# A change to a kernel

A Trainium2 kernel in raw Bass. Each change is traced through the code before it is run; then its result is given, and at the end why.

## The inputs

From the reference program:

~~~python
kernel_name = 'mk_seq_preln_d2_jaxref_r8_31c526'
~~~

The reference program's inputs, by name, type and shape:

~~~text
L0_attn_x: float32 [2, 1024, 128]
L0_attn_Wq: float32 [128, 128]
L0_attn_bq: float32 [128]
L0_attn_Wk: float32 [128, 128]
L0_attn_bk: float32 [128]
L0_attn_Wv: float32 [128, 128]
L0_attn_bv: float32 [128]
L0_attn_Wo: float32 [128, 128]
L0_attn_bo: float32 [128]
L0_ffn_w_gate: float32 [352, 128]
L0_ffn_w_up: float32 [352, 128]
L0_ffn_w_down: float32 [128, 352]
L1_attn_log_A: float32 [128, 32]
L1_attn_B_w: float32 [32, 128]
L1_attn_B_b: float32 [32]
L1_attn_C_w: float32 [32, 128]
L1_attn_C_b: float32 [32]
L1_attn_D_skip: float32 [128]
L1_attn_dt_w: float32 [128, 128]
L1_attn_dt_b: float32 [128]
L1_ffn_gate_w: float32 [128, 8]
L1_ffn_w1: float32 [8, 128, 512]
L1_ffn_b1: float32 [8, 512]
L1_ffn_w2: float32 [8, 512, 128]
L1_ffn_b2: float32 [8, 128]
~~~

## The kernel

This version passes the check below. Parts that the changes do not touch are left out, as marked.

~~~python
from contextlib import ExitStack
import numpy as np
import concourse.bass as bass
from concourse import mybir
F32 = mybir.dt.float32
BF16 = mybir.dt.bfloat16
F32R = mybir.dt.float32r
I32 = mybir.dt.int32
ALU = mybir.AluOpType
ACT = mybir.ActivationFunctionType
AX = mybir.AxisListType
P = 128
BATCH = 2
SEQ = 1024
TOKENS = BATCH * SEQ
D = 128
TILES = TOKENS // P
BANK = 512
CHUNKS = TOKENS // BANK
EPS = 1e-5
HEADS = 16
HD = D // HEADS
QUAD = 4
PASSES = BATCH * HEADS // QUAD
# ... lines 25 to 28 left out
ROWS = 96
ATT_SCALE = 1.0 / float(np.sqrt(np.float32(HD)))
# ... lines 31 to 36 left out
BELOW = float(np.nextafter(np.float32(1.0), np.float32(0.0)))
# ... lines 38 to 40 left out
PAIRS = TILES // 2
FFN = 352
PEEL = 12
RING = 4
QB = 16
NSTATE = 32
ROUNDS = NSTATE // RING
TURNED_FROM = 3
EXPERTS = 8
# ... lines 50 to 56 stand in the diff
def build_kernel(nc, i, out):
    ctx = ExitStack()
    def sb(name, shape, dt=F32):
        return ctx.enter_context(nc.sbuf_tensor(name, shape, dt))
    def sem(name):
        return ctx.enter_context(nc.semaphore(name))
    with ctx:
        ps = ctx.enter_context(nc.psum_tensor("ps", [P, 8, BANK], F32))
        x = sb("x", [P, TILES, D])
        xc = sb("xc", [P, TILES, D])
        sq = sb("sq", [P, TILES, D])
        xt = sb("xt", [P, TOKENS])
        ident = sb("ident", [P, P])
        stat = sb("stat", [P, 4, TILES])
# ... lines 71 to 76 stand in the diff
        wd_t = sb("wd_t", [P, 3, D])
        wdt = sb("wdt", [P, D])
        wbc = sb("wbc", [P, 2, D])
# ... lines 80 to 83 left out
        wgate = sb("wgate", [P, EXPERTS])
        b1r = sb("b1r", [EXPERTS * HT, P])
        b2 = sb("b2", [EXPERTS, D])
        tri = sb("tri", [P, EXPERTS, EXPERTS])
        ssm_t = sb("ssm_t", [P, 3, D])
        b1t = sb("b1t", [P, EXPERTS * (HT + 1)])
        first = sb("first", [P, EXPERTS])
        phase = ExitStack()
        def sb(name, shape, dt=F32):
            return phase.enter_context(nc.sbuf_tensor(name, shape, dt))
        w4 = sb("w4", [P, 4, D])
        perm = sb("perm", [P, 2, P])
        cos = sb("cos", [P, SEQ])
        sin = sb("sin", [P, SEQ])
        rot = sb("rot", [P, 2, 3, BANK])
# ... lines 99 to 104 stand in the diff
        prob = sb("prob", [P, 8, BANK])
        vq = [sb(f"vq{n}", [P, KT, QUAD, VW]) for n in range(SETS)]
        v = sb("v", [P, PASSES, KT, QC])
# ... lines 108 to 119 left out
        den = sb("den", [P, BATCH, HEADS * SEQ // P])
        rden = sq[:].rearrange("p (b t) c -> p b (t c)", b=BATCH)
# ... lines 122 to 132 left out
        cbr = sb("cbr", [P, RING, SEQ])
        abar = sb("abar", [P, RING, SEQ])
        hst = sb("hst", [P, RING, SEQ])
        hc = sb("hc", [P, RING, SEQ])
        dtx = sb("dtx", [P, TOKENS])
        ln_u = sb("ln_u", [P, SEQ])
        a_neg = sb("a_neg", [P, NSTATE])
        dt = sb("dt", [P, TOKENS])
        zt = sb("zt", [P, TOKENS])
# ... lines 142 to 144 left out
        dtxt = sb("dtxt", [P, BATCH, KT, D])
        bt = sb("bt", [P, BATCH, KT, NSTATE])
# ... lines 147 to 154 left out
        w12_h2, w12_l2 = (sb(w, [P, 2, HIDDEN], F32R) for w in ("w12_h2", "w12_l2"))
        over("over_hc", 2 * RING * SEQ - 2 * TOKENS - 4 * HIDDEN)
        comb_t = sb("comb_t", [EXPERTS, TOKENS])
        over("over_ln_u_a_neg", SEQ + NSTATE)
        gate = sb("gate", [P, 2, TOKENS])
# ... lines 160 to 163 left out
        over("over_bt", BATCH * KT * NSTATE)
        w12_h, w12_l = ([sb(f"{w}{n}", [P, 2, HIDDEN], F32R) for n in range(2)] + [late] for w, late in (("w12_h", w12_h2), ("w12_l", w12_l2)))
        lg = sb("lg", [P, TILES, EXPERTS])
        key = sb("key", [P, 2, TILES, EXPERTS])
        is01 = sb("is01", [P, 2, TILES, EXPERTS])
        top = sb("top", [P, 8, TILES])
        comb = sb("comb", [P, TILES, EXPERTS])
# ... lines 171 to 174 left out
        c_dram = nc.dram_tensor("c_dram", (EXPERTS, TOKENS), F32, kind="Internal").ap()
# ... lines 176 to 201 left out
        s_fill = sem("s_fill")
# ... lines 203 to 229 left out
        s_quant = sem("s_quant")
# ... lines 231 to 242 left out
        s_dtw = sem("s_dtw")
        s_zps = sem("s_zps")
# ... lines 245 to 250 stand in the diff
        s_bp2 = sem("s_bp2")
        s_bp3 = sem("s_bp3")
        s_rest3 = sem("s_rest3")
        s_bc = sem("s_bc")
# ... lines 255 to 262 left out
        s_c_out = [sem(f"s_c_out{n}") for n in range(BATCH)]
        s_c = [sem(f"s_c{n}") for n in range(RING)]
        s_dbx = sem("s_dbx")
        s_scan = sem("s_scan")
        s_hc = sem("s_hc")
        s_y3 = sem("s_y3")
        s_selb = sem("s_selb")
        s_lgps = sem("s_lgps")
        s_diff = sem("s_diff")
        s_ediff = sem("s_ediff")
        s_comb = sem("s_comb")
        s_combt_ps = sem("s_combt_ps")
        s_combt = sem("s_combt")
# ... lines 276 to 278 left out
        s_moe = sem("s_moe")
# ... lines 280 to 282 left out
        s_w_h = sem("s_w_h")
        s_w_l = sem("s_w_l")
# ... lines 285 to 288 left out
        s_gate = [sem(f"s_gate{n}") for n in range(2)]
# ... lines 290 to 292 left out
        count = {"dve": 0, "pool": 0}
        def dve_step(ins):
            count["dve"] += 1
            ins.then_inc(s_v1, 1)
            nc.vector.wait_ge(s_v1, count["dve"])
        def pool_step(ins):
            count["pool"] += 1
            ins.then_inc(s_p1, 1)
            nc.gpsimd.wait_ge(s_p1, count["pool"])
        def bc(ap2, n):
            return ap2.unsqueeze(2).to_broadcast([ap2.shape[0], ap2.shape[1], n])
        PIECES = ((0, 0), (0, 1), (1, 1), (1, 0), (2, 0), (2, 1), (3, 0), (3, 1))
        def part(u, n):
# ... lines 306 to 311 stand in the diff
            return m >= TURNED_FROM and (m % 3 != 0 if 12 <= m < NSTATE else m % 4 != 2)
        def unit_of(m):
# ... lines 314 to 319 stand in the diff
        BT_BANK, BACK_BANK = (6, 4), (4, 5, 0, 1)
        Z_BANK, B_BANK, C_BANK = (3, 3, 4, 6), (2, 2, 7, 4), (1, 0, 5, 7)
        def norm_dve_a(k, h, between=None):
            a, b = h * TILES // 2, (h + 1) * TILES // 2
            dve_step(nc.vector.tensor_reduce(stat[:, 0, a:b], x[:, a:b, :], AX.X, ALU.add))
# ... lines 325 to 328 left out
            nc.vector.scalar_tensor_tensor(xc[:, a:b, :], bc(stat[:, 0, a:b], D), -1.0 / D, x[:, a:b, :],
                                           ALU.mult, ALU.add).then_inc(s_centred, 1)
        def norm_dve_var(k, h):
            a, b = h * TILES // 2, (h + 1) * TILES // 2
            nc.vector.wait_ge(s_squared, 2 * k + h + 1 - 2 * (k >= 2))
            nc.vector.tensor_reduce(stat[:, 2, a:b], sq[:, a:b, :], AX.X, ALU.add).then_inc(s_var, 1)
        def norm_dve_scale(k, h):
            a, b = h * TILES // 2, (h + 1) * TILES // 2
# ... lines 337 to 341 left out
        def norm_dve_mean(k, h):
            a, b = h * TILES // 2, (h + 1) * TILES // 2
            dve_step(nc.vector.tensor_reduce(stat[:, 0, a:b], x[:, a:b, :], AX.X, ALU.add))
            nc.vector.tensor_scalar(stat[:, 1, a:b], stat[:, 0, a:b], -1.0 / D, None, ALU.mult).then_inc(s_centred, 1)
        def norm_act(k, h):
            a, b = h * TILES // 2, (h + 1) * TILES // 2
# ... lines 348 to 354 left out
        def spread_act(k, h):
            a, b = h * TILES // 2, (h + 1) * TILES // 2
# ... lines 357 to 364 left out
        def scale_act(k, h):
            a, b = h * TILES // 2, (h + 1) * TILES // 2
# ... lines 367 to 373 left out
        def norm_pool(k, h):
            a, b = h * TILES // 2, (h + 1) * TILES // 2
# ... lines 376 to 379 left out
            pool_step(nc.gpsimd.tensor_scalar(stat[:, 3, a:b], stat[:, 2, a:b], 1.0 / D, EPS, ALU.mult, ALU.add))
            ins = nc.gpsimd.tensor_tensor(stat[:, 3, a:b], stat[:, 3, a:b], expo[:, a:b], ALU.pow)
            if (k, h) in ((1, 1), (2, 0)):
                pool_step(ins)
                ins = nc.gpsimd.tensor_tensor(stat[:, 0, a:b], stat[:, 1, a:b], stat[:, 3, a:b], ALU.mult)
# ... lines 385 to 402 left out
        HID_PIECE = (2, 4, 5, 6)
# ... lines 404 to 407 left out
        def quant(n, src, dst, ready, free=None, scaled=None, rounded=None, before_last=None):
# ... lines 409 to 412 left out
            if n >= 2:
                nc.vector.wait_ge(s_quant, n - 1)
# ... lines 415 to 430 left out
            nc.vector.tensor_tensor(blocks(dst), blocks(q), bc(blk[:, 1], QB), ALU.mult).then_inc(s_quant, 1)
# ... lines 432 to 438 left out
        def _(sp):
# ... lines 440 to 450 left out
            for b, t in (("bv", bv_all), ("bo", bo_all)):
                sp.dma_start(t[:], i["L0_attn_" + b].rearrange("(o c) -> o c", o=1).to_broadcast([P, D])).then_inc(s_const, 16)
            def fill_set(n):
                for k, t in enumerate((qs[n], ks[n])):
                    sp.dma_start(t[PROD:ROWS].rearrange("n f (a h) t -> n (f a) (h t)", h=2), fill[:, k]).then_inc(s_set[n], 16)
# ... lines 456 to 482 left out
            def store_parts(u, groups):
# ... lines 484 to 486 left out
                for g in groups:
                    sp.dma_start(dst[4 * (c // 2) + g, c % 2].rearrange("n c t -> c n t"),
                                 part_rows(u, slice(QC * g, QC * g + QC))).then_inc(s_parts_out[u], 16)
            def load_heads(it, p, f):
                for h in range(QUAD):
                    q, k = (t[bass.ds(it, 1), f].rearrange("o n (d h) t -> (o n d) h t", h=QUAD)[0:2 * HD, h]
                            for t in (q_dram, k_dram))
                    sp.dma_start(km[p][32 * h:32 * h + 32, f], k.unsqueeze(0).to_broadcast([2, 2 * HD, BANK])).then_inc(s_qm[p], 16)
                    for a in range(2):
                        sp.dma_start(qm[p][32 * h + 16 * a:32 * h + 16 * a + 16, f],
                                     q[HD * a:HD * a + HD].unsqueeze(0).to_broadcast([2, HD, BANK])).then_inc(s_qm[p], 16)
            def load_q(it, p, f, done):
                sp.dma_start(qs[p][0:PROD, f], q_dram[bass.ds(it, 1), f].rearrange(
                    "o n (d h) t -> (o n d) (h t)", h=QUAD).unsqueeze(1).to_broadcast([PARTS * HD, PARTS, QUAD * BANK])).then_inc(done, 16)
# ... lines 501 to 518 left out
            sp.wait_ge(s_fill, 1)
# ... lines 520 to 570 left out
            def load_denominators(b):
# ... lines 572 to 575 left out
                sp.dma_start(rden[STORED[b], b], r_dram[b, 0:heads].unsqueeze(1).to_broadcast([heads, HD, SEQ])).then_inc(s_num, 16)
# ... lines 577 to 593 left out
            def load_expert(e, p):
                sp.dma_start(w12[p][:, 0], i["L1_ffn_w1"][bass.ds(e, 1)].rearrange("o c h -> c (o h)")).then_inc(s_w12[p], 16)
                sp.dma_start(w12[p][:, 1].rearrange("p (t c) -> p t c", c=D),
                             i["L1_ffn_w2"][bass.ds(e, 1)].rearrange("o (t p) c -> p (o t) c", p=P)).then_inc(s_w12[p], 16)
            def load_gate(e, p):
                sp.dma_start(gate[:, p], c_dram[bass.ds(e, 1)].to_broadcast([P, TOKENS])).then_inc(s_gate[p], 16)
# ... lines 600 to 639 stand in the diff
                    next_expert(e + 2)
            ov = out.rearrange("b (t p) c -> p (b t) c", p=P)
            for c in range(CHUNKS):
# ... lines 643 to 646 left out
        def _(pool):
            nc.gpsimd.memset(zero[:], 0.0)
            nc.gpsimd.memset(none_b[:], 0.0)
# ... lines 650 to 655 stand in the diff
            pool.wait_ge(s_rstd, 2)
            for n in range(SETS):
                ins = nc.gpsimd.memset(vq[n][:], 1.0)
            pool_step(ins)
            def third_part(u):
# ... lines 661 to 663 left out
                nc.gpsimd.tensor_tensor(part(u, 2), rest[:, b], part(u, 1), ALU.subtract).then_inc(s_part3, 1)
            for u in range(2 * CHUNKS):
# ... lines 666 to 669 left out
                nc.gpsimd.tensor_tensor(rest[:, b], rot[:, b, 2], part(u, 0), ALU.subtract).then_inc(s_rest, 1)
# ... lines 671 to 691 left out
            def outflow(m):
                pool.wait_ge(s_scan, m + 1)
                pool.wait_ge(s_c[m % RING], 16 * (m // RING + 1))
                if m >= RING:
                    pool.wait_ge(s_y3, m - RING + 1)
                nc.gpsimd.tensor_tensor(hc[:, m % RING], hst[:, m % RING], cbr[:, m % RING], ALU.mult).then_inc(s_hc, 1)
            def upper_weights(e):
# ... lines 699 to 702 left out
                nc.gpsimd.tensor_tensor(w12_h[e % 3][:], w12[p], zero[:].unsqueeze(2).to_broadcast([P, 2, HIDDEN]),
                                        ALU.subtract).then_inc(s_w_h, 1)
            def lower_weights(e):
                p = e % 2
                pool.wait_ge(s_w_h, e + 1)
                nc.gpsimd.tensor_tensor(w12_l[e % 3][:], w12[p], w12_h[e % 3][:].bitcast(F32), ALU.subtract).then_inc(s_w_l, 1)
            pool.wait_ge(s_normed, 6)
            for m in range(BATCH * NSTATE - 1):
# ... lines 711 to 713 left out
                if m == 22:
                    lower_weights(0)
                if m == 41:
                    norm_pool(3, 0)
            upper_weights(1)
            lower_weights(1)
            pool.wait_ge(s_hc, BATCH * NSTATE)
# ... lines 721 to 726 stand in the diff
        @block.scalar
        def _(act):
# ... lines 729 to 750 left out
            def one_pass(it, first, earlier, between={}):
                for s in range(STEPS):
                    if s in between:
                        between[s]()
                    for j in range(4):
# ... lines 756 to 759 left out
                        nc.scalar.activation(prob[:, n % 8], ps[:, 4 + (first + n) % 3], ACT.Exp,
# ... lines 761 to 796 left out
            def evacuated(p):
                g, m = divmod(p, 2)
                w = slice(m * 2 * FFN, (m + 1) * 2 * FFN)
# ... lines 800 to 824 left out
            def z_projected(c):
                w = slice(c * BANK, (c + 1) * BANK)
                act.wait_ge(s_zps, 3 * c + 1)
                nc.scalar.activation(zt[:, w], ps[:, Z_BANK[c]], ACT.Identity, bias=cols[:, 0:1]).then_inc(s_z, 1)
# ... lines 829 to 831 left out
            def softplus_exp(b):
                w = slice(b * SEQ, (b + 1) * SEQ)
                act.wait_ge(s_z, 2 * (b + 1))
                nc.scalar.activation(dt[:, w], zt[:, w], ACT.Abs).then_inc(s_e, 1)
                act.wait_ge(s_e, 2 * b + 1)
                nc.scalar.activation(dt[:, w], dt[:, w], ACT.Exp, scale=-1.0).then_inc(s_e, 1)
            def first_parts(b):
                w = slice(b * SEQ, (b + 1) * SEQ)
# ... lines 840 to 850 stand in the diff
                nc.scalar.activation(bcp[64:P, w], bc32[64:P, 0, w], ACT.Copy).then_inc(s_bp2, 1)
            def factors(m):
                b, n = divmod(m, NSTATE)
                if m >= RING:
                    act.wait_ge(s_scan, m - RING + 1)
                nc.scalar.activation(abar[:, m % RING], dt[:, b * SEQ:(b + 1) * SEQ], ACT.Exp,
# ... lines 857 to 865 left out
            def skipped(b):
                w = slice(b * SEQ, (b + 1) * SEQ)
                act.wait_ge(s_dt, 2 * b + 1)
                nc.scalar.activation(zt[:, w], xt[:, w], ACT.Copy, scale=cols[:, 3:4]).then_inc(s_skip, 1)
# ... lines 870 to 881 left out
            nc.scalar.activation(b1t[:], ps[:, 0, 3 * D:3 * D + EXPERTS * (HT + 1)], ACT.Copy).then_inc(s_dtw, 1)
# ... lines 883 to 892 left out
            nc.scalar.activation(a_neg[:], log_a[:], ACT.Exp).then_inc(s_a, 1)
# ... lines 894 to 897 left out
            second_parts(0)
            act.wait_ge(s_a, 2)
            act.wait_ge(s_dt, 1)
# ... lines 901 to 915 left out
            z_projected(3)
            softplus_exp(1)
# ... lines 918 to 926 stand in the diff
                                     ACT.Copy).then_inc(s_combt, 1)
            for m in range(5, BATCH * NSTATE):
                if turned(m):
                    scaled(m)
# ... lines 931 to 944 stand in the diff
                if m == 22:
                    turned_b(1)
                if m == 41:
                    norm_act(3, 0)
# ... lines 949 to 956 stand in the diff
                act.wait_ge(s_l2, m + 1)
                for h in range(HT):
# ... lines 959 to 963 left out
                    if h % 2:
                        act.wait_ge(s_gelu, HT * (m + 1) + h + 1)
                        nc.scalar.activation(act_h[:, m % 2, h - 1:h + 1], act_t[:, m % 2, h - 1:h + 1],
# ... lines 967 to 980 stand in the diff
        def _(dve):
            nc.vector.memset(ps[:, 7], 0.0).then_inc(s_o, 1)
# ... lines 983 to 991 left out
            def values(g):
                b, k0 = divmod(4 * g, KT)
                dve.wait_ge(s_v_ps, g + 1)
                for j in range(4):
                    ins = nc.vector.tensor_tensor(v[:, 4 * b:4 * b + 4, k0 + j, :],
                                                  ps[:, g, j * P:(j + 1) * P].rearrange("p (q c) -> p q c", c=QC),
                                                  bv_all[:].rearrange("p (q c) -> p q c", c=QC), ALU.add)
                ins.then_inc(s_v, 1)
            for u in range(2 * CHUNKS):
# ... lines 1001 to 1009 left out
                nc.vector.scalar_tensor_tensor(rot[:, b, 0], ps[:, 4 + 2 * b], bperm[:, 0, kind:kind + 1],
                                               cos[:, t0:t0 + BANK], ALU.add, ALU.mult)
                ins = nc.vector.scalar_tensor_tensor(rot[:, b, 1], ps[:, 5 + 2 * b], bperm[:, 1, kind:kind + 1],
                                                     sin[:, t0:t0 + BANK], ALU.add, ALU.mult)
                ins.then_inc(s_rope_read, 1)
                dve.wait_ge(s_rope_read, u + 1)
                nc.vector.tensor_tensor(rot[:, b, 2], rot[:, b, 0], rot[:, b, 1], ALU.add).then_inc(s_rope, 1)
# ... lines 1017 to 1020 left out
            def maxima(it):
                whole = isinstance(it, int) and it == 0
                for half in range(2):
# ... lines 1024 to 1043 left out
                    nc.vector.tensor_tensor(nmax_p[:, 16:32], nmax[:, half], nmax_p[:, 0:16], ALU.subtract).then_inc(s_mstep, 1)
# ... lines 1045 to 1053 left out
            def add_bias(b):
                for g in (2 * b, 2 * b + 1):
                    ins = nc.vector.tensor_tensor(x[:, 4 * g:4 * g + 4, :], x[:, 4 * g:4 * g + 4, :],
# ... lines 1057 to 1062 left out
            def divide_late(half):
# ... lines 1064 to 1070 left out
                else:
                    dve.wait_ge(s_o, 2 * PASSES)
                    dve_step(nc.vector.transpose(turned, o_sb[:, 0, :]))
                dve_step(nc.vector.reciprocal(cells[:, :, HD], cells[:, :, HD]))
                dve_step(nc.vector.tensor_tensor(cells[:, :, 0:HD], cells[:, :, 0:HD], bc(cells[:, :, HD], HD), ALU.mult))
                nc.vector.transpose(late[:, half * BANK:(half + 1) * BANK], turned).then_inc(s_late, 1)
            def attention_out(b):
                for g in (2 * b, 2 * b + 1):
                    dve.wait_ge(s_y, g + 1)
                    nc.vector.tensor_tensor(x[:, 4 * g:4 * g + 4, :], x[:, 4 * g:4 * g + 4, :],
                                            ps[:, 4 * b + g % 2, :].rearrange("p (t c) -> p t c", c=D), ALU.add).then_inc(s_res, 1)
# ... lines 1082 to 1096 left out
            def hidden(g, halfway=None, multiplied=None, **order):
                for m in range(2):
# ... lines 1099 to 1101 left out
                    w = slice(m * 2 * FFN, (m + 1) * 2 * FFN)
# ... lines 1103 to 1107 left out
                quant(HID_PIECE[g], hid[:, g % 2], hid_q[:, g % 2], (s_hid, 2 * g + 2), **order)
            def down(g):
                dve.wait_ge(s_down, g + 1)
                nc.vector.tensor_tensor(x[:, 4 * g:4 * g + 4, :], x[:, 4 * g:4 * g + 4, :],
                                        ps[:, 7].rearrange("p (t c) -> p t c", c=D), ALU.add).then_inc(s_res, 1)
# ... lines 1113 to 1123 left out
            def bc_projected(c):
                w = slice(c * BANK, (c + 1) * BANK)
                for n in range(1 + c // 2):
                    dve.wait_ge(s_zps, 3 * c + n + 2)
                    nc.vector.tensor_scalar(bc32[:, n, w], ps[:, (B_BANK, C_BANK)[n][c]], cols[:, 1 + n:2 + n], None, ALU.add).then_inc(s_bc, 1)
# ... lines 1129 to 1135 stand in the diff
                nc.vector.tensor_tensor(bc32[64:P, 0, w], bc32[64:P, 0, w], bcp[64:P, w], ALU.subtract).then_inc(s_rest3, 1)
# ... lines 1137 to 1148 stand in the diff
                nc.vector.tensor_tensor(dtx[:, w], dt[:, w], xt[:, w], ALU.mult).then_inc(s_dt, 1)
            def b_lost(b):
                w = slice(b * SEQ, (b + 1) * SEQ)
                dve.wait_ge(s_bp2, b + 1)
                nc.vector.tensor_tensor(bcp[96:P, w], bc32[96:P, 0, w], bcp[96:P, w], ALU.subtract).then_inc(s_bp3, 1)
            def inflow(m):
# ... lines 1155 to 1158 left out
                nc.vector.tensor_tensor(inflow_ps(m), dtx[:, b * SEQ:(b + 1) * SEQ].rearrange("p (k t) -> p k t", k=2),
                                        inflow_ps(m), ALU.mult).then_inc(s_dbx, 1)
            def scan(m):
# ... lines 1162 to 1166 left out
                if m >= RING:
                    dve.wait_ge(s_hc, m - RING + 1)
                nc.vector.tensor_tensor_scan(hst[:, m % RING], abar[:, m % RING], inflow_ps(m).rearrange("p k t -> p (k t)"),
                                             0.0, ALU.mult, ALU.add).then_inc(s_scan, 1)
            def add_scanned(b):
                dve.wait_ge(s_y3, NSTATE * (b + 1))
                nc.vector.tensor_tensor(x_half(x, b), x_half(x, b), ps[:, 6:8].rearrange("p k t -> p (k t)"),
                                        ALU.add).then_inc(s_res, 1)
# ... lines 1175 to 1182 left out
            dve.wait_ge(s_bc, BC_DONE[0])
            softplus_lost(0)
# ... lines 1185 to 1191 left out
            dve.wait_ge(s_dt, 2)
# ... lines 1193 to 1199 left out
            scan(2)
            scan(3)
            bc_projected(2)
# ... lines 1203 to 1208 stand in the diff
                nc.vector.tensor_tensor(xl[:, w], ps[:, 4 + c % 2], xh[:, w].bitcast(F32), ALU.subtract).then_inc(s_xl, 1)
            def pick_two(b):
                t = slice(8 * b, 8 * b + 8)
                row = lambda n: bc(top[:, n, t], EXPERTS)
                order = first[:].unsqueeze(1).to_broadcast([P, 8, EXPERTS])
                dve.wait_ge(s_lgps, b + 1)
                dve_step(nc.vector.tensor_copy(lg[:, t], ps[:, 4, 0:8 * EXPERTS].rearrange("p (t e) -> p t e", e=EXPERTS)))
                left = lg[:, t]
                for n in range(2):
                    dve_step(nc.vector.tensor_reduce(top[:, n, t], left, AX.X, ALU.max))
                    dve_step(nc.vector.tensor_tensor(key[:, n, t], left, row(n), ALU.is_equal))
                    dve_step(nc.vector.tensor_tensor(key[:, n, t], key[:, n, t], order, ALU.mult))
                    dve_step(nc.vector.tensor_reduce(top[:, 6 + n, t], key[:, n, t], AX.X, ALU.max))
                    dve_step(nc.vector.tensor_tensor(is01[:, n, t], key[:, n, t], row(6 + n), ALU.is_equal))
                    if n == 0:
                        dve_step(nc.vector.scalar_tensor_tensor(comb[:, t], is01[:, 0, t], FAR_BELOW, lg[:, t], ALU.mult, ALU.add))
                        left = comb[:, t]
                nc.vector.tensor_tensor(top[:, 2, t], top[:, 1, t], top[:, 0, t], ALU.subtract).then_inc(s_diff, 1)
            def gates(b):
                t = slice(8 * b, 8 * b + 8)
                dve.wait_ge(s_ediff, b + 1)
                dve_step(nc.vector.tensor_scalar(top[:, 4, t], top[:, 3, t], 1.0, None, ALU.add))
                dve_step(nc.vector.reciprocal(top[:, 4, t], top[:, 4, t]))
                dve_step(nc.vector.tensor_tensor(top[:, 5, t], top[:, 3, t], top[:, 4, t], ALU.mult))
                for n in range(2):
                    ins = nc.vector.tensor_tensor(is01[:, n, t], is01[:, n, t], bc(top[:, 4 + n, t], EXPERTS), ALU.mult)
                dve_step(ins)
                nc.vector.tensor_tensor(comb[:, t], is01[:, 0, t], is01[:, 1, t], ALU.add).then_inc(s_comb, 1)
            for m in range(5, BATCH * NSTATE):
# ... lines 1238 to 1251 stand in the diff
                if m == 20:
                    dve_step(nc.vector.tensor_reduce(first[:], tri[:], AX.X, ALU.add))
                    dve_step(nc.vector.tensor_scalar(first[:], first[:], -1.0, float(EXPERTS), ALU.mult, ALU.add))
# ... lines 1255 to 1261 left out
                if m == 49:
                    lower_x(0)
# ... lines 1264 to 1269 stand in the diff
                for h in (0, 2):
                    dve.wait_ge(s_act_h, 2 * m + h // 2 + 1)
                    nc.vector.tensor_tensor(act_l[:, m % 2, h:h + 2], act_t[:, m % 2, h:h + 2],
                                            act_h[:, m % 2, h:h + 2].bitcast(F32), ALU.subtract).then_inc(s_act_l, 1)
# ... lines 1274 to 1280 stand in the diff
                if e == EXPERTS - 1:
                    nc.vector.scalar_tensor_tensor(term[:, c], ps[:, 6 + m % 2], shift, gate[:, e % 2, w], ALU.add, ALU.mult).then_inc(s_moe, 1)
                    return
                if e == 0:
                    nc.vector.scalar_tensor_tensor(acc[:, w], ps[:, 6 + m % 2], shift, gate[:, 0, w], ALU.add, ALU.mult).then_inc(s_moe, 1)
                    return
                nc.vector.scalar_tensor_tensor(term[:, 0], ps[:, 6 + m % 2], shift, gate[:, e % 2, w], ALU.add, ALU.mult).then_inc(s_term, 1)
                dve.wait_ge(s_term, sum(unit_of(j)[0] > 0 for j in range(m + 1)))
                nc.vector.tensor_tensor(acc[:, w], acc[:, w], term[:, 0], ALU.add).then_inc(s_moe, 1)
            def add_experts(c):
                dve.wait_ge(s_back, c + 1)
                nc.vector.tensor_tensor(x[:, 4 * c:4 * c + 4, :], x[:, 4 * c:4 * c + 4, :],
                                        ps[:, BACK_BANK[c]].rearrange("p (t c) -> p t c", c=D), ALU.add).then_inc(s_final, 1)
            last = BATCH * NSTATE - 1
            dve.wait_ge(s_c[last % RING], 16 * (last // RING + 1))
            dve.wait_ge(s_y3, last - RING + 1)
# ... lines 1297 to 1303 stand in the diff
            second_parts(1)
            norm_dve_var(3, 1)
            combine(0)
            norm_dve_scale(3, 1)
            second_parts(2)
            combine(1)
            lower_x(2)
            second_parts(3)
            combine(2)
            lower_x(3)
            second_parts(4)
# ... lines 1315 to 1322 stand in the diff
            for c in range(2):
                add_experts(c)
            combine(UNITS - 1)
            for c in range(2, CHUNKS):
# ... lines 1327 to 1332 stand in the diff
                                 ident[:] if order == 2 else perm[:, order],
                                 start=True, stop=True, is_transpose=True)
# ... lines 1335 to 1340 stand in the diff
            def project_in(u):
                c, kind = PIECES[u]
# ... lines 1343 to 1375 left out
            def score_pair(it, p, u):
                half, qt, kk, pair = u // 16, u % 16 // 4, u % 4 // 2, u % 2
                pe.wait_ge(s_max, 32 * it + u - 1)
                for n in range(2):
                    rows = slice(32 * (2 * pair + n), 32 * (2 * pair + n + 1))
# ... lines 1381 to 1459 left out
            def turn_weights():
                pe.wait_ge(s_quant, 1)
# ... lines 1462 to 1485 left out
            def turn_hidden(g):
                pe.wait_ge(s_quant, HID_PIECE[g] + 1)
# ... lines 1488 to 1507 left out
            def turn_first_x():
                pe.wait_ge(s_quant, 2)
# ... lines 1510 to 1521 left out
            pe.wait_ge(s_quant, X_PIECE[1] + 1)
# ... lines 1523 to 1535 left out
            nc.tensor.transpose(ps[:, 0, 3 * D + EXPERTS * HT:3 * D + EXPERTS * (HT + 1)], b2[:],
                                ident[0:EXPERTS, 0:EXPERTS]).then_inc(s_dtw_ps, 1)
            def project(c):
                pe.wait_ge(s_xt, 8 + c // 2 * 2 + 2)
                for n, bank in enumerate((Z_BANK[c], B_BANK[c], C_BANK[c])):
                    if c in (1, 3):
                        if (c, n) == (1, 0):
                            pe.wait_ge(s_z, 1)
                        elif (c, n) == (1, 1):
                            pe.wait_ge(s_bc, 1)
                        elif (c, n) == (3, 1):
                            pe.wait_ge(s_z, 3)
                        elif (c, n) == (3, 2):
                            pe.wait_ge(s_bc, 3)
# ... lines 1550 to 1563 left out
            def fill(m):
# ... lines 1565 to 1580 left out
            def turn_dtx(b):
                pe.wait_ge(s_dt, 2 * (b + 1))
                for half in range(2):
                    for k in range(4 * half, 4 * half + 4):
                        mm = nc.tensor.transpose(ps[:, 4 + half, k % 4 * P:(k % 4 + 1) * P],
                                                 dtx[:, b * SEQ + k * P:b * SEQ + (k + 1) * P], ident[:])
# ... lines 1587 to 1594 left out
            def clear_total(b):
                if b:
                    pe.wait_ge(s_res, 8 + b)
                for k in range(2):
                    nc.tensor.matmul(ps[:, 6 + k], none_b[:, 0:1].to_broadcast([P, P]), bcp[:, b * SEQ + k * BANK:b * SEQ + (k + 1) * BANK],
                                     start=True, stop=False)
            def total(m):
                b, n = divmod(m, NSTATE)
                pe.wait_ge(s_hc, m + 1)
                if n == 0:
                    clear_total(b)
                    pe.wait_ge(s_skip, b + 1)
                    for k in range(KT):
                        nc.tensor.matmul(ps[:, 6 + k // 4, k % 4 * P:(k % 4 + 1) * P], zt[:, b * SEQ + k * P:b * SEQ + (k + 1) * P], ident[:],
                                         start=False, stop=False, is_transpose=True)
                for k in range(KT):
                    mm = nc.tensor.matmul(ps[:, 6 + k // 4, k % 4 * P:(k % 4 + 1) * P], hc[:, m % RING, k * P:(k + 1) * P], ident[:],
                                          start=False, stop=(n == NSTATE - 1 and k % 4 == 3), is_transpose=True)
                mm.then_inc(s_y3, 1)
            LAG = RING + 1
            fill(0)
            fill(1)
            turn_dtx(0)
            turn_b(0)
            fill(2)
# ... lines 1620 to 1622 left out
            fill(3)
            project(2)
            fill(4)
            project(3)
            def logits(b):
                pe.wait_ge(s_xt, 12 + 2 * b + 2)
                pe.wait_ge(s_xl, 2 * b + 2)
                for t in range(8 * b, 8 * b + 8):
                    mm = nc.tensor.matmul(ps[:, 4, t % 8 * EXPERTS:(t % 8 + 1) * EXPERTS], xt[:, t * P:(t + 1) * P], wgate[:],
                                          start=True, stop=True)
                mm.then_inc(s_lgps, 1)
            def turn_gates(b):
                pe.wait_ge(s_comb, b + 1)
                for t in range(8):
                    mm = nc.tensor.transpose(ps[0:EXPERTS, 4 + t // 4, (t % 4) * P:(t % 4 + 1) * P], comb[:, 8 * b + t, :], ident[:])
                mm.then_inc(s_combt_ps, 1)
            for m in range(LAG, BATCH * NSTATE):
                if m == NSTATE:
                    pe.wait_ge(s_bp3, 2)
                fill(m)
                if m == LAG:
                    pe.wait_ge(s_z, CHUNKS)
                    pe.wait_ge(s_bc, BC_DONE[1])
# ... lines 1646 to 1650 left out
                if m == 48:
                    turn_pe(3, 0, 4)
# ... lines 1653 to 1658 stand in the diff
                nc.tensor.matmul(dst, w_l, r_h, start=start, stop=False)
                nc.tensor.matmul(dst, w_h, r_l, start=False, stop=False)
                return nc.tensor.matmul(dst, w_h, r_h, start=False, stop=stop)
            def first_product(m, halves=(0, 1)):
                e, c = unit_of(m)
                p = e % 3
                w = slice(c * BANK, (c + 1) * BANK)
                pe.wait_ge(s_w_l, e + 1)
                pe.wait_ge(s_xl, c + 1)
                for h in range(2 * halves[0], 2 * halves[-1] + 2):
                    pe.wait_ge(s_gelu, HT * m + h + 1)
                    cols = slice(h * P, (h + 1) * P)
                    split_product(ps[:, h], w12_h[p][:, 0, cols], w12_l[p][:, 0, cols], xh[:, w], xl[:, w],
                                  True, True).then_inc(s_l1, 1)
            def second_product(m):
                p = unit_of(m)[0] % 3
                pe.wait_ge(s_moe, m + 1)
                for h in range(HT):
                    if h % 2 == 0:
                        pe.wait_ge(s_act_l, 2 * m + h // 2 + 1)
                    cols = slice(h * D, (h + 1) * D)
                    mm = split_product(ps[:, 6 + m % 2], w12_h[p][:, 1, cols], w12_l[p][:, 1, cols],
                                       act_h[:, m % 2, h], act_l[:, m % 2, h], h == 0, h == HT - 1)
                mm.then_inc(s_l2, 1)
            def turn_acc(c):
                pe.wait_ge(s_moe, 2 + UNITS - 2 * CHUNKS + c + 1)
                if c >= 2:
                    pe.wait_ge(s_gelu, HT * UNITS + c - 1)
                nc.tensor.matmul(ps[:, BACK_BANK[c]], none_b[:, 0:1].to_broadcast([P, P]), bcp[:, 0:BANK], start=True, stop=False)
# ... lines 1688 to 1690 left out
            def turn_term(c):
                pe.wait_ge(s_moe, 2 + UNITS - CHUNKS + c + 1)
# ... lines 1693 to 1696 left out
            pe.sem_inc(s_l2, 2)
            pe.wait_ge(s_scan, BATCH * NSTATE)
            first_product(0, (0,))
# ... lines 1700 to 1718 stand in the diff
                    turn_acc(0)
                    turn_acc(1)
                if m == UNITS - 2:
# ... lines 1722 to 1727 left out
def constants():
    f32 = np.float32
    inv = f32(1.0) / np.power(f32(10000.0), np.arange(0, HD, 2, dtype=f32) / f32(HD)).astype(f32)
    ang = (np.arange(SEQ, dtype=f32)[:, None] * inv[None, :]).astype(f32).astype(np.float64)
    ang = np.concatenate([ang, ang], axis=-1).T
    sign = np.where(np.arange(HD) % 2 == 0, -1.0, 1.0)[:, None]
    order = np.arange(P).reshape(HEADS // QUAD, QUAD, HD).transpose(0, 2, 1).ravel()
    perm = np.zeros((2, P, P), f32)
    perm[0, order, np.arange(P)] = 1
    perm[1, order ^ 1, np.arange(P)] = 1
    sel = np.zeros((P, NSTATE), f32)
    for part in (0, 64, 96):
        sel[part + np.arange(NSTATE), np.arange(NSTATE)] = 1
    tri = np.tril(np.ones((EXPERTS, EXPERTS), f32), -1)
    return {
        "ident": np.eye(P, dtype=f32),
        "perm": perm,
        "sel": sel,
        "tri": np.broadcast_to(tri, (P, EXPERTS, EXPERTS)).copy(),
        "cos": np.tile(np.cos(ang), (HEADS, 1)).astype(f32)[order],
        "sin": np.tile(np.sin(ang) * sign, (HEADS, 1)).astype(f32)[order],
    }
def kernel(**inputs):
# ... lines 1751 to 1754 left out
    for name, a in {**inputs, **constants()}.items():
        a = np.ascontiguousarray(a)
        arrays["in_" + name] = a
        aps[name] = nc.dram_tensor("in_" + name, a.shape, mybir.dt.from_np(a.dtype), kind="ExternalInput").ap()
    out = nc.dram_tensor("out_x", (BATCH, SEQ, D), F32, kind="ExternalOutput").ap()
# ... lines 1760 to 1762 left out
~~~

## The check

Each version is built for the chip and then run in the instruction-level simulator with its race detector on. The run must end, and the outputs must be finite and agree with the reference within bounds. A version can fail by a data race, a semaphore race, a deadlock, NaN or inf, wrong values, a read of memory that it has not written, or a refusal by the build. The simulator fills memory that was never written with NaN and refuses most reads of bytes that still belong to an earlier tile.

## Change 1, to the kernel above

~~~diff
--- before.py
+++ after.py
@@ -50,7 +50,8 @@
 HIDDEN = 512
 HT = HIDDEN // P
 UNITS = EXPERTS * CHUNKS
-FIRST_UNITS = ((0, 0), (0, 1), (1, 0), (1, 1), (0, 2), (0, 3), (1, 2), (1, 3))
+EARLY = 3
+FIRST_UNITS = tuple((e, 2 * b + c) for b in range(BATCH) for e in range(EARLY) for c in range(2))
 FAR_BELOW = -3.0e38
 WF = 6 * D + FFN
 QMAX = 4 * FFN
@@ -71,6 +72,7 @@
         zero = sb("zero", [P, 2])
         none_b = sb("none_b", [P, 2], BF16)
         expo = sb("expo", [P, TILES])
+        euler = sb("euler", [P, TILES // 2])
         wf = sb("wf", [P, WF])
         wfq = sb("wfq", [P, WF])
         wgu_t = sb("wgu_t", [P, 2, FFN])
@@ -99,6 +101,7 @@
         rest = sb("rest", [P, 2, BANK])
         parts = sb("parts", [P, 6, PARTS, BANK], BF16)
         fill = sb("fill", [4 * (ROWS - PROD), 2, 2 * BANK], BF16)
+        blank = fill[:, 0, 0:BANK]
         stacks = [[sb(f"{w}{n}", [ROWS, 2, QUAD, BANK], BF16) for w in ("qs", "ks")] for n in reversed(range(SETS))][::-1]
         qs, ks = ([pair[n] for pair in stacks] for n in range(2))
         qm, km = ([sb(f"{w}{n}", [P, 2, BANK], BF16) for n in range(SETS)] for w in ("qm", "km"))
@@ -245,6 +248,7 @@
         s_z = sem("s_z")
         s_e = sem("s_e")
         s_u = sem("s_u")
+        s_lost = sem("s_lost")
         s_ln = sem("s_ln")
         s_dt = sem("s_dt")
         s_bp = sem("s_bp")
@@ -306,6 +310,10 @@
             return parts[:, u, n] if u < 6 else num_b[:, (PARTS * (u - 6) + n) * BANK:(PARTS * (u - 6) + n + 1) * BANK]
         def part_rows(u, rows):
             return parts[rows, u] if u < 6 else num_b[rows, PARTS * (u - 6) * BANK:PARTS * (u - 5) * BANK].rearrange("c (n t) -> c n t", t=BANK)
+        def grown(b):
+            return ps[:, 4:6].rearrange("p k t -> p (k t)") if b else dtx[:, 0:SEQ]
+        def logs(b):
+            return ps[:, 4:6].rearrange("p k t -> p (k t)") if b else ln_u[:]
         def inflow_ps(m):
             return ps[:, 2 * (m % 2):2 * (m % 2) + 2, :]
         def turned(m):
@@ -314,6 +322,10 @@
             return FIRST_UNITS[m] if m < len(FIRST_UNITS) else divmod(m, CHUNKS)
         def last_unit(e):
             return max(m for m in range(UNITS) if unit_of(m)[0] == e)
+        def gate_loads(e, b):
+            if e < EARLY:
+                return ((1, 3), (1, 2), (2, 4))[e][b]
+            return e // 2 + (3 if e % 2 == 0 else 2)
         def turned_before(m):
             return sum(turned(j) for j in range(m))
         BC_DONE = (2, 6)
@@ -600,40 +612,50 @@
             sp.wait_ge(s_wft_ps, 1)
             load_expert(0, 0)
             load_expert(1, 1)
+            def next_expert(e):
+                sp.wait_ge(s_w_l, e - 1)
+                load_expert(e, e % 2)
             def load_c(m):
                 if m >= RING:
                     sp.wait_ge(s_hc, m - RING + 1)
                 b, n = divmod(m, NSTATE)
                 sp.dma_start(cbr[:, m % RING], s_dram[b, n:n + 1].to_broadcast([P, SEQ])).then_inc(s_c[m % RING], 16)
-            for b in range(BATCH):
+            def store_c(b):
                 if b:
                     sp.wait_ge(s_bc, BC_DONE[1])
                 else:
                     sp.wait_ge(s_cc, 2)
                 sp.dma_start(s_dram[b], bc32[0:NSTATE, 1, b * SEQ:(b + 1) * SEQ]).then_inc(s_c_out[b], 16)
-                if b == 0:
-                    sp.wait_ge(s_c_out[0], 16)
-                    sp.wait_ge(s_quant, HID_PIECE[3] + 1)
-                    for m in range(RING):
-                        load_c(m)
-            sp.wait_ge(s_c_out[1], 16)
-            for m in range(RING, BATCH * NSTATE):
+            store_c(0)
+            sp.wait_ge(s_c_out[0], 16)
+            sp.wait_ge(s_quant, HID_PIECE[3] + 1)
+            for m in range(BATCH * NSTATE):
+                if m == NSTATE // 2:
+                    store_c(1)
+                if m == NSTATE - 4:
+                    next_expert(2)
+                if m == NSTATE:
+                    sp.wait_ge(s_c_out[1], 16)
                 load_c(m)
+            def load_half_gate(e, b):
+                w = slice(b * SEQ, (b + 1) * SEQ)
+                sp.dma_start(gate[:, e % 2, w], c_dram[e:e + 1, w].to_broadcast([P, SEQ])).then_inc(s_gate[e % 2], 16)
             def first_gates(b):
                 w = slice(b * SEQ, (b + 1) * SEQ)
                 sp.wait_ge(s_combt, b + 1)
                 sp.dma_start(c_dram[:, w], comb_t[:, w]).then_inc(s_comb_out, 16)
                 sp.wait_ge(s_comb_out, 16 * (b + 1))
                 for e in range(2):
-                    sp.dma_start(gate[:, e, w], c_dram[e:e + 1, w].to_broadcast([P, SEQ])).then_inc(s_gate[e], 16)
-            def next_expert(e):
-                sp.wait_ge(s_w_l, e - 1)
-                load_expert(e, e % 2)
+                    load_half_gate(e, b)
             first_gates(0)
-            next_expert(2)
             next_expert(3)
+            sp.wait_ge(s_moe, 2 + FIRST_UNITS.index((0, 1)) + 1)
+            load_half_gate(2, 0)
             first_gates(1)
-            for e in range(2, EXPERTS):
+            next_expert(4)
+            sp.wait_ge(s_moe, 2 + FIRST_UNITS.index((0, 3)) + 1)
+            load_half_gate(2, 1)
+            for e in range(EARLY, EXPERTS):
                 sp.wait_ge(s_moe, 2 + last_unit(e - 2) + 1)
                 load_gate(e, e % 2)
                 if e + 2 < EXPERTS:
@@ -650,6 +672,7 @@
             nc.gpsimd.memset(wo_late[:], 0.0)
             nc.gpsimd.memset(fill[:, 0], 0.0)
             nc.gpsimd.memset(fill[:, 1], 1.0).then_inc(s_fill, 1)
+            nc.gpsimd.memset(euler[:], float(np.exp(1.0)))
             pool_step(nc.gpsimd.memset(expo[:], -0.5))
             for h in range(2):
                 norm_pool(0, h)
@@ -721,6 +744,8 @@
             upper_weights(2)
             lower_weights(2)
             norm_pool(3, 1)
+            pool.wait_ge(s_diff, 2)
+            nc.gpsimd.tensor_tensor(top[:, 3, 8:16], euler[:], top[:, 2, 8:16], ALU.pow).then_inc(s_ediff, 1)
             for e in range(3, EXPERTS):
                 upper_weights(e)
                 lower_weights(e)
@@ -840,11 +865,10 @@
                 act.wait_ge(s_bc, BC_DONE[b])
                 nc.scalar.activation(bcp[:, w], bc32[:, 0, w], ACT.Copy).then_inc(s_bp, 1)
             def softplus_ln(b):
-                w = slice(b * SEQ, (b + 1) * SEQ)
                 act.wait_ge(s_u, b + 1)
                 if b:
-                    act.wait_ge(s_dt, 2 * b)
-                nc.scalar.activation(ln_u[:], dtx[:, w], ACT.Ln).then_inc(s_ln, 1)
+                    act.wait_ge(s_lost, b + 1)
+                nc.scalar.activation(logs(b), grown(b), ACT.Ln).then_inc(s_ln, 1)
             def second_parts(b):
                 w = slice(b * SEQ, (b + 1) * SEQ)
                 act.wait_ge(s_rest3, b + 1)
@@ -918,9 +942,9 @@
             def turn_and_round(g):
                 turn_act(3, g, 4 + g % 2)
                 nc.scalar.activation(xh[:, g * BANK:(g + 1) * BANK], ps[:, 4 + g % 2], ACT.Copy).then_inc(s_xh, 1)
-            def second_gate(b):
-                act.wait_ge(s_diff, b + 1)
-                nc.scalar.activation(top[:, 3, 8 * b:8 * b + 8], top[:, 2, 8 * b:8 * b + 8], ACT.Exp).then_inc(s_ediff, 1)
+            def second_gate():
+                act.wait_ge(s_diff, 1)
+                nc.scalar.activation(top[:, 3, 0:8], top[:, 2, 0:8], ACT.Exp).then_inc(s_ediff, 1)
             def turned_gates(b):
                 act.wait_ge(s_combt_ps, b + 1)
                 nc.scalar.activation(comb_t[:, b * SEQ:(b + 1) * SEQ].rearrange("e (g t) -> e g t", t=BANK), ps[0:EXPERTS, 4:6],
@@ -931,14 +955,14 @@
                 if m == NSTATE:
                     act.wait_ge(s_dt, 3)
                 factors(m)
-                if m == 6:
+                if m == 7:
                     softplus_ln(1)
                 if m == 10:
                     first_parts(1)
-                if m == 14:
-                    second_parts(1)
                 if m == 16:
                     skipped(1)
+                if m == 17:
+                    second_parts(1)
                 if m == 20:
                     turned_dtx(1, 0)
                     turned_dtx(1, 1)
@@ -949,8 +973,9 @@
                 if m == 51:
                     turn_and_round(0)
                     turn_and_round(1)
-                if m == 60:
-                    second_gate(0)
+                if m == 58:
+                    second_gate()
+            turned_gates(0)
             act.sem_inc(s_gelu, HT)
             def unit(m, halfway=None):
                 e, c = unit_of(m)
@@ -967,14 +992,10 @@
                                              ACT.Copy).then_inc(s_act_h, 1)
             for m in range(UNITS):
                 unit(m, (lambda: turn_and_round(2)) if m == 3 else None)
-                if m == 0:
-                    turned_gates(0)
                 if m == 1:
                     norm_act(3, 1)
                 if m == 3:
                     turn_and_round(3)
-                if m == 4:
-                    second_gate(1)
                 if m == 6:
                     turned_gates(1)
         @block.vector
@@ -1129,7 +1150,9 @@
             def softplus_u(b):
                 w = slice(b * SEQ, (b + 1) * SEQ)
                 dve.wait_ge(s_e, 2 * b + 2)
-                nc.vector.tensor_scalar(dtx[:, w], dt[:, w], 1.0, None, ALU.add).then_inc(s_u, 1)
+                if b:
+                    dve.wait_ge(s_bc, BC_DONE[1])
+                nc.vector.tensor_scalar(grown(b), dt[:, w], 1.0, None, ALU.add).then_inc(s_u, 1)
             def b_rest(b):
                 w = slice(b * SEQ, (b + 1) * SEQ)
                 dve.wait_ge(s_bp, b + 1)
@@ -1137,12 +1160,13 @@
             def softplus_lost(b):
                 w = slice(b * SEQ, (b + 1) * SEQ)
                 dve.wait_ge(s_u, b + 1)
-                dve_step(nc.vector.scalar_tensor_tensor(dt[:, w], dtx[:, w], 1.0, dt[:, w], ALU.subtract, ALU.subtract))
+                nc.vector.scalar_tensor_tensor(dt[:, w], grown(b), 1.0, dt[:, w], ALU.subtract, ALU.subtract).then_inc(s_lost, 1)
+                dve.wait_ge(s_lost, b + 1)
             def softplus_dt(b):
                 w = slice(b * SEQ, (b + 1) * SEQ)
                 dve.wait_ge(s_ln, b + 1)
-                dve_step(nc.vector.tensor_tensor(dt[:, w], ln_u[:], dt[:, w], ALU.subtract))
-                nc.vector.scalar_tensor_tensor(dt[:, w], zt[:, w], 0.0, dt[:, w], ALU.max, ALU.add).then_inc(s_dt, 1)
+                dve_step(nc.vector.tensor_tensor(logs(b), logs(b), dt[:, w], ALU.subtract))
+                nc.vector.scalar_tensor_tensor(dt[:, w], zt[:, w], 0.0, logs(b), ALU.max, ALU.add).then_inc(s_dt, 1)
             def inflow_factor(b):
                 w = slice(b * SEQ, (b + 1) * SEQ)
                 dve.wait_ge(s_dt, 2 * b + 1)
@@ -1203,6 +1227,7 @@
             scan(4)
             bc_projected(3)
             softplus_u(1)
+            softplus_lost(1)
             def lower_x(c):
                 w = slice(c * BANK, (c + 1) * BANK)
                 dve.wait_ge(s_xh, c + 1)
@@ -1238,14 +1263,12 @@
                 if m == NSTATE:
                     dve.wait_ge(s_dt, 2 * BATCH)
                 inflow(m)
-                if m == 6:
-                    softplus_lost(1)
                 scan(m)
-                if m == 8:
+                if m == 9:
                     softplus_dt(1)
-                if m == 10:
+                if m == 11:
                     inflow_factor(1)
-                if m == 13:
+                if m == 12:
                     b_rest(1)
                 if m == 18:
                     b_lost(1)
@@ -1264,6 +1287,8 @@
                     lower_x(1)
                 if m == 53:
                     pick_two(0)
+                if m == 59:
+                    gates(0)
             dve.sem_inc(s_moe, 2)
             dve.wait_ge(s_dtw, 2)
             def second_parts(m):
@@ -1274,7 +1299,7 @@
             def combine(m):
                 e, c = unit_of(m)
                 w = slice(c * BANK, (c + 1) * BANK)
-                dve.wait_ge(s_gate[e % 2], 16 * (1 + c // 2 if e < 2 else e // 2 + 2))
+                dve.wait_ge(s_gate[e % 2], 16 * gate_loads(e, c // 2))
                 dve.wait_ge(s_l2, m + 3)
                 dve.wait_ge(s_moe, m + 2)
                 shift = b1t[:, EXPERTS * HT + e:EXPERTS * HT + e + 1]
@@ -1297,7 +1322,6 @@
             dve.wait_ge(s_scan, last + 1)
             dve.wait_ge(s_hc, last)
             nc.vector.tensor_tensor(hc[:, last % RING], hst[:, last % RING], cbr[:, last % RING], ALU.mult).then_inc(s_hc, 1)
-            gates(0)
             add_scanned(1)
             second_parts(0)
             norm_dve_a(3, 1)
@@ -1315,8 +1339,8 @@
             combine(3)
             pick_two(1)
             second_parts(5)
+            combine(4)
             gates(1)
-            combine(4)
             for m in range(6, UNITS):
                 second_parts(m)
                 combine(m - 1)
@@ -1327,6 +1351,11 @@
                 add_experts(c)
         @block.tensor
         def _(pe):
+            def keep_running(count):
+                for n in range(count):
+                    nc.tensor.matmul(ps[:, 3], none_b[0:ROWS, 0:1].to_broadcast([ROWS, P]), blank, start=True, stop=True)
+            pe.wait_ge(s_fill, 1)
+            keep_running(14)
             pe.wait_ge(s_w, 16 * N_W)
             for n, (w, order) in enumerate(((0, 0), (0, 1), (1, 0), (1, 1), (2, 2), (3, 2))):
                 nc.tensor.matmul(ps[:, 4 + n // 4, (n % 4) * D:(n % 4 + 1) * D], w4[:, w, :],
@@ -1335,6 +1364,7 @@
             for n in range(2):
                 mm = nc.tensor.matmul(ps[:, 5, 2 * D + 2 * n:2 * D + 2 * n + 2], perm[:, n], bqk[:], start=True, stop=True)
             mm.then_inc(s_wt_ps, 1)
+            keep_running(10)
             turn_pe(0, 0)
             turn_pe(0, 1)
             pe.wait_ge(s_wt, 3)
@@ -1653,6 +1683,8 @@
                     turn_pe(3, 1, 5)
                 if m == 53:
                     logits(0)
+                if m == 62:
+                    turn_gates(0)
             for m in range(BATCH * NSTATE - LAG, BATCH * NSTATE - 2):
                 total(m)
             def split_product(dst, w_h, w_l, r_h, r_l, start, stop):
@@ -1700,19 +1732,17 @@
             total(BATCH * NSTATE - 2)
             total(BATCH * NSTATE - 1)
             first_product(0, (1,))
-            turn_gates(0)
             first_product(1)
             pe.wait_ge(s_res, 8 + BATCH)
             for m in range(UNITS):
                 if m >= 1 and m + 1 < UNITS:
                     first_product(m + 1)
                 if m == 2:
-                    pe.wait_ge(s_combt, 1)
                     turn_pe(3, 2, 4)
                     turn_pe(3, 3, 5)
+                second_product(m)
                 if m == 3:
                     logits(1)
-                second_product(m)
                 if m == 5:
                     turn_gates(1)
                 if m == UNITS - 3:
~~~

### Trace

1. Diff in order.
- `EARLY = 3` and `FIRST_UNITS`: now 12 units.
- New `euler` [P,8]. `blank` is a view of `fill`. New semaphore `s_lost`.
- `grown`/`logs`: for b=1 these are PSUM banks 4-5; for b=0, dtx and ln_u.
- `gate_loads` counts per-expert gate DMAs.
- SP: `store_c(1)` moves to m=16, `next_expert(2)` to m=28; half-gate loads for expert 2; `next_expert(4)` comes out of the loop.
- Pool: euler memset; pow for the second gate half.
- ACT: `softplus_ln(1)`, `second_parts(1)`, `second_gate` and `turned_gates(0)` move.
- DVE: softplus(1), `b_rest(1)`, `gates(0)` and `gates(1)` move.
- PE: `keep_running` on bank 3; `turn_gates(0)` at m=62; the `s_combt` wait removed; `logits(1)` after `second_product(3)`.

2. `keep_running`: are the operands legal and written? `load_q` gives PROD = PARTS*PARTS*HD. With three parts that is 72, so fill has 4*(96-72)=96 rows, equal to ROWS. Stationary is [96,128] bf16, moving is [96,512] bf16, and the output is one bank. PARTS stands in left-out lines. `memset(none_b[:], 0.0)` and `memset(fill[:, 0], 0.0)` precede the memset that raises `s_fill`. Each Q7 core pops Pool instructions in order, and an instruction completes when all eight cores have finished, so `s_fill` covers the earlier memsets. Before both bursts PE has filled only banks 4-5, and DVE touched only bank 7. The next bank 3 writes are PE's own and follow in order.

3. `euler`: it is written before `pool_step(nc.gpsimd.memset(expo...))`, whose wait covers it. The pow runs on Pool with SBUF operands of shape [P,8], the ALU op already used with `expo`. It costs 32 bytes per partition; the total cannot be formed from the printed lines.

4. softplus for b=1 in banks 4-5: who else holds them? Z c=2 and B c=3 use bank 4, C c=2 uses bank 5. `s_e` ≥ 4 follows `s_z` ≥ 4, so ACT's read of Z is finished. `s_bc` increments are 1+1+2+2=6, and `dve.wait_ge(s_bc, BC_DONE[1])` covers B and C. `fill` uses banks 0-3 and totals use 6-7. The next printed PE writer is `turn_dtx(1)`, which waits `s_dt` ≥ 4, after both PSUM reads in `softplus_dt(1)`.

5. Is the chain inside ordered and legal? The DVE add raises `s_u`; `softplus_lost` waits it, reads PSUM with SBUF dt and raises `s_lost`; ACT waits `s_lost` ≥ 2 before the in-place Ln; `softplus_dt` waits `s_ln` ≥ 2. Each DVE instruction has at most one PSUM tensor input, and all writes are fp32. For b=0 ln_u is rewritten only after `s_ln` ≥ 1, and dt is read after `s_lost` ≥ 1. The removed `s_dt` wait protected ln_u, which b=1 no longer uses.

6. Loop order: ACT m=7 does Ln, DVE m=9 consumes it; `scan(9)` needs `factors(9)`, issued after Ln. ACT m=10 makes `s_bp`, DVE m=12 waits it. `b_rest(1)` makes `s_rest3`, ACT m=17 waits it and raises `s_bp2`, DVE m=18 waits that. `skipped(1)` at 16 needs `s_dt` 3, made at DVE 9. No cycle. `inflow_factor(1)` slips from 10 to 11. The PE index of `turn_dtx(1)` is left out; ACT takes the result at m=20. A PE call at m=10 would block fill(11), but no printed line puts it there.

7. SP: `store_c(1)` waits `s_bc` 6, reached before DVE's loop, and m=32 waits its completion before row 32 is loaded. `next_expert(2)` waits `s_w_l` ≥ 1, made at Pool m=22, while loads through 27 are already issued. w12[0] has been fully read by `lower_weights(0)` by then.

8. Early gates: pick_two(0) at DVE 53, ACT exp at 58, `gates(0)` at 59, PE transpose at 62, then `turned_gates(0)`. `factors(59)` follows the exp, and DVE 59 needs nothing of PE beyond fill(59). Banks 4-5 are free, because pick_two copied bank 4 and lower_x(1) read bank 5 first. No cycle.

9. Do the earlier writes of comb_t and gate hit live bytes? The `over_...` names put comb_t over dtx and gate over dt and zt. The first stores touch only columns 0:SEQ. b=0 dtx was last read by `inflow(30)`, b=0 dt by `factors(31)`, b=0 zt by `total(0)`; all stand before the producers in the `s_comb`, `s_combt_ps`, `s_combt` chain. `inflow(62)` and `factors(63)` read the second halves, which stay untouched.

10. The removed `pe.wait_ge(s_combt, 1)`: can `turn_pe(3,2,4)` overwrite bank 4 under ACT? At m=2, `first_product(3)` has waited `s_gelu` ≥ 13, which needs ACT gelus of unit 2. The PSUM page of the Trainium skill calls the ScalarE queue strict FIFO, and `turned_gates(0)` precedes every unit. The order survives without that wait.

11. Unit order: (0,0),(0,1),(1,0),(1,1),(2,0),(2,1),(0,2),(0,3),(1,2),(1,3),(2,2),(2,3), then m=12 gives (3,0). All 32 occur once, and expert 0 starts each acc chunk.

12. Gate counts. `s_gate[0]`: e0 b0 = 1, e2 b0 = 2, e0 b1 = 3, e2 b1 = 4, e4 = 5, e6 = 6. `s_gate[1]`: 1, 2, then e3 = 3, e5 = 4, e7 = 5. `gate_loads` yields the same. Can two loads in flight fill one count, the hazard the skill's DMA page describes? The e2 b0 load waits `s_moe` ≥ 4, after combine(0) took 16. The e0 b1 load needs `s_combt` 2, hence gates(1), placed after combine(4) took 32. The e2 b1 load waits `s_moe` ≥ 10, after combine(6) took 48. The e4 load needs `s_moe` ≥ 14, after combine(10) took 64. Every count is consumed before the next increment starts.

13. Deadlock around unit 4: combine(4) needs e2 b0, issued before SP blocks in `first_gates(1)`. gates(1) needs `s_ediff` 2 from Pool, which needs only `s_diff` 2 from pick_two(1), after combine(3); that takes `s_l2` ≥ 6 from `second_product(3)`, now ahead of logits(1). logits(1) waits lower_x(3), which needs combine(2) and unit 3. `turn_gates(1)` follows `second_product(5)`, needing `s_moe` ≥ 6. unit(6) needs `s_l2` ≥ 7 from `second_product(4)`. combine(6) waits `first_gates(1)` after `turned_gates(1)`, and unit 7 follows. All advance.

14. `s_ediff`: Pool's increment waits `s_diff` 2, which DVE raises after gates(0) took the first one, so it cannot satisfy that wait.

15. Weights: expert 2 is needed at first_product(4), and Pool prepares it before its new wait. Expert 3 is needed at unit 12 and its buffer frees after unit 7. The wait in `upper_weights` is in left-out lines; `last_unit` adapts if it uses it. `next_expert(4)` waits `s_w_l` ≥ 3, and the loop resumes with expert 5.

16. Weighing: no printed line yields a fault. The riskiest new accesses are the second gate load on a shared semaphore, closed by combine(4) standing before gates(1), and PSUM 4-5 as softplus scratch, closed by the `s_bc` wait and `s_dt` ≥ 4. Remaining doubt lies in the unseen PE index of `turn_dtx(1)` and the wait in `upper_weights`. The forecast is that it should pass.

Verdict before the run: it passes the check (chance of passing: 84 in 100).

### Result

The version failed with a data race.

~~~text
RaceCondition: Single-core race (core 0)
WRITE(w12_h2) without proper synchronization with prior op READ(hc) which is PE instruction #2775, but this WRITE is only synchronized with PE instructions through #2774.
Prior Instruction I-9198 :  PE Matmult wait:S[s_hc]>=61 out=[dt.float32@ps_set+3072:[[4096, 128], [1, 128]]] in=[dt.float32@ident_set:[[128, 128], [1, 128]], dt.float32@hc_set:[[4096, 128], [1, 128]]] start_tensor_calc=False stop_tensor_calc=False is_transpose=True tile_size=(128, 128) tile_position=(0, 0) 
Current Instruction I-1106 :  PL TensorTensor wait:S[s_w12_0]>=64 out=[dt.float32r@w12_h2_set:[[1024, 128], [1, 1024]]] in=[dt.float32@wf_set:[[1120, 128], [1, 1024]], dt.float32@zero_set:[[2, 128], [1, 2], [0, 512]]] op=AluOpType.subtract  update:S[s_w_h]++1
~~~

## Trying a fix

Pool's `TensorTensor` is `upper_weights(2)`, writing `w12_h2` after `s_w12_0` reaches 64. The prior PE read has `s_hc` >= 61, so it is the first matmul of `total(60)`, reading `hc` slot 0, whose bytes `w12_h2` reuses. Pool's own `s_hc` wait for 64 follows DVE's last product, which waited only `s_y3` >= 60, so it ends at `total(59)`. Formerly `next_expert(2)` followed `first_gates(0)`: `s_combt` came after `turn_gates(0)`, after `total(63)`, and the weight DMA carried that order. Calling it at `m == NSTATE - 4` removed it. Pool needs every total's completion. A wait for `s_y3` 64 before `upper_weights(2)` supplies this, also protects `w12_l2`, likely over slot 1, and keeps the early DMA, whose own destination is `wf`.

~~~diff
--- before.py
+++ after.py
@@ -742,4 +742,5 @@
             lower_weights(1)
             pool.wait_ge(s_hc, BATCH * NSTATE)
+            pool.wait_ge(s_y3, BATCH * NSTATE)
             upper_weights(2)
             lower_weights(2)
~~~

Each total raises `s_y3` once, so 64 covers all PE reads of `hc`. `total(63)` needs DVE's final product, expert 0's weights, `lower_x(0)` and ACT's `s_gelu` increment; ACT reaches that after `turn_gates(0)`, issued at PE m=62. None needs Pool's expert 2, so no cycle appears. Nothing is allocated. The remaining risk is a fault this stop hid, such as the unseen wait in `upper_weights` for experts 3 and up or the new unit order. Chance of passing: 84 in 100.

The patched version passed the check.

The run confirms that the wait orders Pool's write behind PE's reads of `hc`; the patched version was not run on a chip. "Pool needs every total's completion" is false: `total(61)`, count 62, is the last reader of the two slots that are likely overlaid. Waiting for 64 therefore over-orders and gives up the overlap of Pool's expert 2 rounding with `total(62)` and `total(63)`. The early load stays.

## Why change 1 failed

The deciding rule is in the message and the code: an overlaid buffer is free only after its last reader, and `s_hc` counts writes of `hc`, not PE's reads. Before the change the load's wait on `s_combt` supplied that order. Moving `turn_gates(0)` to `m == 62`, ahead of `total(60)`, cut it a second time: `s_combt` no longer implies those reads, even for a load left after `first_gates(0)`. The Trainium skill's architecture overview says that engines synchronize only through semaphores, so a chip could overwrite `hc` under PE; whether the timing lets it was not run.

The trace in hindsight. Step 7 went wrong. It closed the early load with "w12[0] has been fully read by `lower_weights(0)` by then", which covers only the DMA's destination. It did not list what the old place after `first_gates(0)` had implied for the consumer, `upper_weights(2)`.

Step 15's "Pool prepares it before its new wait" assumed the destination `w12_h2` was free. Step 9 examined the overlays of `comb_t` and `gate` but never `over_hc`. Step 8 accepted the early `turn_gates(0)` without noting that its old place after `total(63)` had ordered later work behind PE's reads of `hc`.

The printed lines gave enough to suspect the fault: `w12_h2` stands just before `over("over_hc", ...)`, and `pool.wait_ge(s_hc, BATCH * NSTATE)` counts producers. The claim in step 16 that no printed line yields a fault falls with this.

The gate counts and unit order recount correctly, and the patched version passed with both unchanged.

To carry over. When a load is issued earlier, list the waits its old position carried and check the instruction that consumes it: a write to an overlaid destination must be ordered after the last read of the old buffer, for example by a count that the reader raises or by a chain of waits that starts after that read, as `s_combt` and the load did before the change.
